# A change to a kernel

A Trainium2 kernel in raw Bass. Each change is traced through the code before it is run; then its result is given, and at the end why.

## The inputs

From the reference program:

~~~python
kernel_name = 'mk_decoder_postln_d1_seqx_r4_cb35d7'
~~~

The reference program's inputs, by name, type and shape:

~~~text
x: float32 [4, 1024, 256]
ctx_1024: float32 [4, 64, 256]
L0_attn_W_in: float32 [512, 256]
L0_attn_conv_w: float32 [256, 1, 5]
L0_attn_conv_b: float32 [256]
L0_attn_a_param: float32 [256]
L0_attn_W_out: float32 [256, 256]
L0_attn_ln_w: float32 [256]
L0_attn_ln_b: float32 [256]
L0_xattn_Wq: float32 [256, 256]
L0_xattn_Wk: float32 [256, 256]
L0_xattn_Wv: float32 [256, 256]
L0_xattn_gru_wih: float32 [768, 256]
L0_xattn_gru_whh: float32 [768, 256]
L0_xattn_gru_bih: float32 [768]
L0_xattn_gru_bhh: float32 [768]
L0_xattn_slot_norm_w: float32 [256]
L0_xattn_input_norm_w: float32 [256]
L0_ffn_gate_w: float32 [8, 256]
L0_ffn_expert_w: float32 [8, 256, 256]
~~~

## The kernel

This version passes the check below. Parts that the changes do not touch are left out, as marked.

~~~python
from contextlib import ExitStack
import concourse.bass as bass
from concourse import mybir
ALU = mybir.AluOpType
ACT = mybir.ActivationFunctionType
F32 = mybir.dt.float32
F32R = mybir.dt.float32r
I32 = mybir.dt.int32
AX_X = mybir.AxisListType.X
P = 128
BANK = 512
EPS_LN = 1e-5
EPS_RMS = 1e-6
EPS_ATTN = 1e-6
B = 4
ITERS = 3
RSQRT_SEED = 0x5F3759DF
PASSES = ((0, 0), (1, 0), (0, 1))
def decoder_layer(nc, x, xT, ctxT, vecs, w_inT, w_outT, wq, wkT, wvT, wihT, whhT, gateT, expertT,
                  lnw, lnb, ident_in, order_in, out, x1_dram):
    TOK, D = x.shape
    M = ctxT.shape[1] // B
    T = TOK // B
    C = D // P
    J = T // BANK
    TJ = BANK // P
    NT = T // P
    G3 = wihT.shape[1]
    E = gateT.shape[1]
    K = 5
    HALO = K // 2
    V_CB, V_A, V_SN, V_IN, V_BIH, V_BHH = K, K + 1, K + 2, K + 3, K + 4, K + 7
    NV = K + 10
    STEPS = ITERS * B
    U = J * C
# ... lines 36 to 39 left out
    CW = P + NS
    NTL = TOK // P + E - 1
    TG = 3
# ... lines 43 to 45 left out
    assert C == 2 and J == 2 and TJ == 4 and 2 * M == P and vecs.shape[2] == NV
# ... lines 47 to 58 left out
    with root:
        def space(stack, side=None):
            def sb(name, shape, dt=F32):
                return stack.enter_context(nc.sbuf_tensor(name, shape, dt, side=side))
            return sb
        def sem(name):
            return root.enter_context(nc.semaphore(name))
        sb = space(root)
        psum = root.enter_context(nc.psum_tensor("psum", [P, 8, BANK], F32))
# ... lines 68 to 70 left out
        early_lo = sba("early_lo", [P, C * B * T + 2 * C * HALO])
        alias.close()
        slots = [sb("slots_hi", [P, C, B, T], F32R), sb("slots_lo", [P, C, B, T], F32R)]
        sb("slots_end", [P, 2 * C * HALO])
        full = sb("slots_full", [P, C, B, T])
        gru = sb("gru", [P, 2 * B, BANK])
        vec = sb("vec", [P, C, NV])
        ident = sb("ident", [P, P])
# ... lines 79 to 85 left out
        s_hi, s_lo, sq_done, ssum_done = sem("s_hi"), sem("s_lo"), sem("sq_done"), sem("ssum_done")
        def col(c, i):
            return vec[:, c, i:i + 1]
# ... lines 89 to 117 left out
        x1_T, x1_ev, x1_hi, x1_lo = sem("x1_T"), sem("x1_ev"), sem("x1_hi"), sem("x1_lo")
        x1_rest, x1_low = sem("x1_rest"), sem("x1_low")
        x1_saved = [sem(f"x1_saved_{i}") for i in range(2)]
        cx_in, kv_in, wq_in, w2_in, w4_in = sem("cx_in"), sem("kv_in"), sem("wq_in"), sem("w2_in"), sem("w4_in")
# ... lines 122 to 131 stand in the diff
        r_mm, hn_mm, xn_mm, z_mm = sem("r_mm"), sem("hn_mm"), sem("xn_mm"), sem("z_mm")
        r_act, z_act, n_act, t_dve, t2_dve = sem("r_act"), sem("z_act"), sem("n_act"), sem("t_dve"), sem("t2_dve")
        d_pool, e_dve, s_dve = sem("d_pool"), sem("e_dve"), sem("s_dve")
        ss_hi, ss_lo, ss_mm, ss_ln, rstd_done = (
# ... lines 136 to 142 left out
        route, rank_mm, dest_step, send_set = (
            sem("route"), sem("rank_mm"), sem("dest_step"), sem("send_set"))
        row_out = [sem(f"row_out_{g}") for g in range(5)]
        tab, base_set, more_set = sem("tab"), sem("base_set"), sem("more_set")
# ... lines 147 to 192 left out
        R_B, Z_B, HN_B, XN_B, S_B = 0, 2, 4, 5, 6
        PAIRS = ITERS * 2
        QU = 2 * U
        NB = 2 * J
        LAST = PAIRS - 1
        UL = QU * LAST
        ew = full[:, :, 0:2, :].rearrange("p c b t -> p c (b t)")
        GROUPS = ((0, NT), (NT, NT), (2 * NT, NT), (3 * NT, TJ), (3 * NT + TJ, TJ))
        NGRP = len(GROUPS)
        BANK_OF = (6, 7, 6, 7, 6, 7, 6, 7, 6, 7, 6, 6, 7, 6, 7, 6, 7, 6, 7, 7, 6, 7, 6, 7, 7, 6, 7, 6, 7, 6, 4, 5)
# ... lines 203 to 247 left out
        def blk(j):
            return slice(j * BANK, (j + 1) * BANK)
        def seq(k, h):
            return 2 * (k % 2) + h
        def place(q):
            return q // U, (q // C) % J, q % C
        def block_of(i):
            return i // J, blk(i % J)
        def square_sum(f, m):
            return ssb[:, (NB * f + m) % 2, :]
# ... lines 258 to 286 left out
        a_cnt, a_full, a_ends, a_first, a_from, a_rise = (
            sbg(f"soon_{name}", [P, E]) for name in ("cnt", "full", "ends", "first", "from", "rise"))
        a_passed = sbg("soon_passed", [P, NSOON, E])
        a_exp, a_row = sbg("soon_exp", [P, NSOON]), sbg("soon_row", [P, NSOON])
        a_base, a_off = sbg("soon_base", [P, NSOON], I32), sbg("soon_off", [P, NSOON], I32)
        ring.close()
# ... lines 293 to 299 stand in the diff
            return v_ih[b // 2][:, b % 2, w, :]
        HG = G3 // 2
        BM = B * M
        CT = C * T
        H_AT, L_AT = 2 * CT, 2 * CT
        def matrix(flat, at_col, n):
            return flat[:, at_col:at_col + C * n].rearrange("p (c n) -> p c n", c=C)
        def by_tokens(v):
            return v.rearrange("p j (t d) -> p j t d", d=D)
        xF = [matrix(early_hi, CT, T), matrix(early_hi, H_AT + CT, T)]
        cvs = [matrix(early_lo, CT, T), full[:, :, B - 1, :]]
        val = matrix(early_lo, L_AT + CT, T + 2 * HALO)
        fourth = early_hi[:].rearrange("p (c b t) -> p c b t", c=C, b=B)[:, :, B - 1, :]
        xts = [by_tokens(xt[:].rearrange("p (j t) d -> p j (t d)", j=J)), by_tokens(full[:, :, 1, :])]
# ... lines 314 to 324 stand in the diff
        GB, VB, OB = 0, 2, 4
        TBS = (6, 7, 0, 1)
        MB = 2
        TAPS = K - 1
        H2 = NT // 2
# ... lines 330 to 332 left out
        def turn_bank(i):
            return TBS[i % 4] if i < H2 * (B - 1) else TBS[i % 2]
        def value_bank(i):
            return TBS[i % 2] if i < B else VB + i % 2
        def half(h):
            return slice(h * M, (h + 1) * M)
        def cols_of(j):
            return slice(j * BANK, (j + 1) * BANK)
        def tiles(j):
            return slice(j * TJ, (j + 1) * TJ)
        with nc.Block() as block:
            @block.sync
            def _(sp):
# ... lines 346 to 358 left out
                def save(b):
                    for j in range(J):
                        sp.wait_ge(x1_ev, H2 * b + H2 // J * (j + 1))
                        sp.dma_start(x1_f[:, :, b, cols_of(j)], full[:, :, b, cols_of(j)]).then_inc(x1_saved[b // 2], 16)
                sp.dma_start(wi[:, :, D:2 * D], chunks(w_inT)[:, :, D:2 * D]).then_inc(v1_in, 16)
                sp.dma_start(xF[0][:, :, cols_of(0)], xT_v[:, :, 0, cols_of(0)]).then_inc(x_in[0], 16)
                sp.dma_start(vec[:], vecs).then_inc(vec_in, 16)
                sp.dma_start(xF[0][:, :, cols_of(1)], xT_v[:, :, 0, cols_of(1)]).then_inc(xh_in, 16)
                sp.dma_start(wi[:, :, 0:D], chunks(w_inT)[:, :, 0:D]).then_inc(g1_in, 16)
                sp.dma_start(whh_r, chunks(whhT)).then_inc(w2_in, 16)
                sp.dma_start(ident[:], ident_in).then_inc(consts_in, 16)
# ... lines 370 to 407 left out
                sp.wait_ge(ss_mm, NB * (PAIRS - 2))
                sp.wait_ge(ss_lo, NB * (PAIRS - 2))
                sp.wait_ge(ssum_done, NB * (PAIRS - 2))
                for i in range(2):
                    sp.wait_ge(x1_saved[i], 16 * NB)
                for i in range(NB + 2):
# ... lines 414 to 417 left out
                for i in range(NB + 2, 2 * NB):
# ... lines 419 to 446 left out
            def _(act):
                def values(b, c):
# ... lines 449 to 451 left out
                    for j in range(J):
                        act.wait_ge(val_mm, J * n + j + 1)
                        act.activation(val[:, c, HALO + j * BANK:HALO + (j + 1) * BANK],
                                       psum[:, VB + j, :], ACT.Copy).then_inc(val_ev, 1)
# ... lines 456 to 458 left out
                    act.activation(cvs[b % 2][:, c, :], val[:, c, 0:T], ACT.Identity, bias=col(c, V_CB),
                                   scale=col(c, 0)).then_inc(tap_act, 1)
                    if b > 1:
                        act.wait_ge(out_mm, NT * (b - 1))
                    for j in range(J):
                        act.wait_ge(gate_mm, J * n + j + 1)
                        act.activation(gates[:, b % 2, c, cols_of(j)], psum[:, GB + j, :],
                                       ACT.Sigmoid).then_inc(gate_ev, 1)
                def window(w):
# ... lines 468 to 476 left out
                    act.activation(rss[:, lo:hi], rss[:, lo:hi], ACT.Exp, scale=-0.5).then_inc(ln_act, 1)
                def first_rows(b):
                    act.wait_ge(off1, b + 1)
                    for t in range(NT):
                        act.activation(res[:, b % 2, t, :], res[:, b % 2, t, :], ACT.Identity,
                                       bias=nms[:, 0, t:t + 1], scale=rss[:, 0, t:t + 1]).then_inc(n1_done, 1)
                def second_rows(b, lo=0, hi=NT):
                    act.wait_ge(off2, b + 1)
                    for t in range(lo, hi):
                        act.activation(res[:, b % 2, t, :], res[:, b % 2, t, :], ACT.Identity,
                                       bias=nms[:, 1, t:t + 1], scale=rss[:, 1, t:t + 1]).then_inc(n2_done, 1)
                def row_roots(b):
                    act.wait_ge(ms_step, 2 * b + 2)
                    act.activation(rrs[:, b], rrs[:, b], ACT.Ln, bias=epsc[:, 0:1]).then_inc(rr_act, 1)
                    act.wait_ge(rr_act, 2 * b + 1)
                    act.activation(rrs[:, b], rrs[:, b], ACT.Exp, scale=-0.5).then_inc(rr_act, 1)
                def context_squares():
# ... lines 494 to 500 stand in the diff
                        for c in range(C):
                            act.activation(w[:, c, :], w[:, c, :], ACT.Copy, scale=col(c, V_IN)).then_inc(kv_scaled, 1)
                    act.wait_ge(ctx_ms, 1)
                    act.preload_act_table_set("natural_log_exp_and_others")
                    act.activation(crs, psum[:, TBS[1], 0:BM], ACT.Ln, bias=epsc[:, 0:1]).then_inc(ctx_act, 1)
                    act.wait_ge(ctx_act, 1)
                    act.activation(crs, crs, ACT.Exp, scale=-0.5).then_inc(ctx_act, 1)
                def keys_values():
                    for c in range(C):
                        act.wait_ge(k_mm, c + 1)
                        act.activation(kT[:, c, :], psum[:, TBS[c], 0:BM], ACT.Copy, scale=SCALE).then_inc(k_ev, 1)
                    for c in range(C):
                        act.wait_ge(v_mm, c + 1)
                        twice = psum[:, OB + c, 0:BM].rearrange("p (b h m) -> p b h m", b=B, h=1).broadcast_to(
                            [P, B, 2, M])
                        act.activation(v_sb[:, c], twice, ACT.Copy).then_inc(v_ev, 1)
# ... lines 517 to 526 stand in the diff
                    act.wait_ge(vp_mm, i + 1)
                    act.activation(vp(0, b)[:, h * HG:(h + 1) * HG], psum[:, value_bank(i), 0:HG],
                                   ACT.Copy).then_inc(vp_hi, 1)
                def value_low(i):
                    b, h = i // 2, i % 2
                    act.wait_ge(vp_sub, i + 1)
                    act.activation(vp(1, b)[:, h * HG:(h + 1) * HG], psum[:, value_bank(i), 0:HG],
                                   ACT.Copy).then_inc(vp_lo, 1)
                def new_slots(b, lo=0, hi=H2):
                    if b == B - 1:
                        act.wait_ge(add_done, NT * B)
                    for q in range(lo, hi):
                        i = H2 * b + q
                        tok_cols = slice(2 * q * P, 2 * (q + 1) * P)
                        turned = psum[:, turn_bank(i), :].rearrange("p (c n) -> p c n", c=C)
                        act.wait_ge(x1_T, 2 * i + 2)
# ... lines 543 to 550 stand in the diff
                        act.wait_ge(x1_rest, i + 1)
                        act.activation(slots[1][:, :, b, tok_cols],
                                       psum[:, turn_bank(i), :].rearrange("p (c n) -> p c n", c=C),
                                       ACT.Copy).then_inc(x1_low, 1)
                def spread_roots(f, bank):
# ... lines 556 to 558 left out
                    act.activation(pair_banks(inv), psum[:, bank:bank + J, :], ACT.Copy,
                                   scale=float(D)).then_inc(rstd_done, 1)
# ... lines 561 to 564 left out
                def first_normaliser():
# ... lines 566 to 568 left out
                    act.activation(inv[:], inv[:], ACT.Exp, scale=-1.0).then_inc(d_rd, 1)
# ... lines 570 to 622 left out
                new_slots(2, 0, H2 // 2)
                first_normaliser()
                new_slots(2, H2 // 2, H2)
                window(6)
                row_roots(3)
                def ss_high(f, m):
                    n = NB * (f - 2) + m
# ... lines 630 to 632 left out
                    act.activation(ssp[0][:, n % 2, :], square_sum(f, m), ACT.Copy).then_inc(ss_hi, 1)
                def rms(f):
                    act.wait_ge(ss_mm, NB * (f - 1))
                    act.wait_ge(attn_done, f)
                    act.preload_act_table_set("natural_log_exp_and_others")
                    act.activation(pair_banks(inv), psum[:, S_B:S_B + J, :], ACT.Ln,
                                   bias=epsc[:, 0:1]).then_inc(ss_ln, 1)
                    act.wait_ge(ss_ln, f - 1)
                    act.activation(inv[:], inv[:], ACT.Exp, scale=-0.5).then_inc(rstd_done, 1)
# ... lines 642 to 646 left out
                def normaliser(f):
                    act.wait_ge(d_mm, f + 1)
                    act.preload_act_table_set("natural_log_exp_and_others")
                    act.activation(pair_banks(inv), psum[:, S_B:S_B + J, :], ACT.Ln,
                                   bias=epsc[:, 1:2]).then_inc(d_ln, 1)
                    act.wait_ge(d_ln, f + 1)
                    act.activation(inv[:], inv[:], ACT.Exp, scale=-1.0).then_inc(d_rd, 1)
                    act.preload_act_table_set("sigmoid_and_others")
                def r_gate(k, q):
                    c, u = q % C, QU * k + q
                    act.wait_ge(r_mm, u + 1)
                    if u > 2:
                        act.wait_ge(s_dve, u - 2)
                    act.activation(X(u), psum[:, R_B + u % 2, :], ACT.Sigmoid,
                                   bias=brz[:, c, 0:1]).then_inc(r_act, 1)
                def n_gate(k, q):
                    c, u = q % C, QU * k + q
                    act.wait_ge(t2_dve, u + 1)
                    act.activation(X(u), X(u), ACT.Tanh, bias=col(c, V_BIH + 2)).then_inc(n_act, 1)
                def z_gate(k, q):
                    c, u = q % C, QU * k + q
                    act.wait_ge(z_mm, u + 1)
                    if u > 2:
                        act.wait_ge(s_dve, u - 2)
                    act.activation(Z(u), psum[:, Z_B + u % 2, :], ACT.Sigmoid,
                                   bias=brz[:, c, 1:2]).then_inc(z_act, 1)
                def squares(k, m):
                    h, j = m // J, m % J
                    act.wait_ge(s_dve, QU * k + C * (m + 1))
                    act.wait_ge(ssum_done, NB * k + m)
                    act.activation(sqb[:], full[:, :, seq(k, h), blk(j)], ACT.Square).then_inc(sq_done, 1)
# ... lines 678 to 690 left out
                def copy_turned(i):
# ... lines 692 to 694 left out
                    act.activation(wT[:, i % TG].rearrange("p c n -> p (c n)"), turned(i),
                                   ACT.Copy).then_inc(turn_ev, 1)
                def inverse(p):
# ... lines 698 to 701 left out
                    act.activation(rs3[:, r, t], rs3[:, r, t], ACT.Exp, scale=-0.5).then_inc(rs_done, 1)
                def normalise(p):
# ... lines 704 to 708 left out
                    for t in range(tiles_of.start, tiles_of.stop):
                        i = TG * g + t
                        act.activation(og[:, i % (4 * TG), :], expert_out(i), ACT.Identity,
                                       bias=nm3[:, r, t:t + 1], scale=rs3[:, r, t:t + 1]).then_inc(out_ready, 1)
                        if g < NE and t < TG - 1 and TG * g + 6 + t < NSOON:
                            copy_turned(TG * g + 6 + t)
                act.wait_ge(bias_set, C)
# ... lines 716 to 729 left out
                spread_roots(1, S_B)
# ... lines 731 to 804 left out
                for q, (first, second, third, fourth) in enumerate((
# ... lines 806 to 852 left out
            def _(pool):
                def add_bias(b):
                    for q in range(H2):
                        j, a = 2 * q // TJ, 2 * q % TJ
                        part = xts[b][:, j, a:a + 2, :]
                        pool.wait_ge(res_done, H2 * b + q + 1)
                        bias = lb[:].rearrange("p (a d) -> p a d", a=1).broadcast_to([P, 2, D])
                        pool.tensor_tensor(part, part, bias, ALU.add).then_inc(xb_done, 1)
                def scale_context():
# ... lines 862 to 875 stand in the diff
                    pool.memset(mean_h[h][:, other].bitcast(F32), 0.0).then_inc(consts_set, 1)
                pool.memset(mean_f[:], 1.0 / D)
                pool.memset(val[:, :, 0:HALO], 0.0).then_inc(consts_set, 1)
                pool.memset(val[:, :, HALO + T:], 0.0).then_inc(consts_set, 1)
                pool.memset(epsc[:, 0:1], EPS_RMS).then_inc(consts_set, 1)
                pool.memset(epsc[:, 1:2], EPS_ATTN).then_inc(consts_set, 1)
                pool.memset(epsc[:, 2:3], EPS_LN).then_inc(consts_set, 1)
# ... lines 883 to 902 stand in the diff
                    u = QU * k + q
                    pool.wait_ge(n_act, u + 1)
                    if u == 1:
# ... lines 906 to 908 left out
                    pool.tensor_tensor(DF(u), full[:, c, seq(k, h), blk(j)], X(u), ALU.subtract).then_inc(d_pool, 1)
                def add_squares(k, m):
                    n = NB * k + m
# ... lines 912 to 917 left out
                def low(k, m, c):
                    h, j = m // J, m % J
                    b = seq(k, h)
                    pool.wait_ge(s_hi, NB * k + m + 1)
                    last = pool.tensor_tensor(slots[1][:, c, b, blk(j)], full[:, c, b, blk(j)],
                                              slots[0][:, c, b, blk(j)].bitcast(F32), ALU.subtract)
                    if c == C - 1:
                        last.then_inc(s_lo, 1)
                def add_x1(i):
                    b, cols = block_of(i)
                    pool.wait_ge(x1_in3[i % 2], 16 * (i // 2 + 1))
                    pool.wait_ge(s_dve, UL - QU + C * (i + 1))
                    pool.tensor_tensor(full[:, :, b, cols], full[:, :, b, cols], x1b[:, i % 2],
# ... lines 931 to 962 left out
                def eye_columns():
                    for c in range(C):
                        pool.tensor_copy(eyeg[:, c, 0:P], ident[:]).then_inc(rc_set, 1)
# ... lines 966 to 1010 left out
                for g, (t0, n) in enumerate(GROUPS):
# ... lines 1012 to 1016 left out
            def _(pe):
                def project(b, lo=0, hi=C):
                    pe.wait_ge(x_in[b % 2], 16 * (b // 2 + 1))
                    for c in range(lo, hi):
                        n = C * b + c
                        for bank, done, free, at_col in ((VB, val_mm, val_ev, D + c * P), (GB, gate_mm, gate_ev, c * P)):
                            if n == 0 and bank == GB:
                                pe.wait_ge(g1_in, 16)
                            for j in range(J):
                                if n == 0 and bank == VB and j == 1:
# ... lines 1027 to 1029 left out
                                for k in range(C):
                                    last = pe.matmul(psum[:, bank + j, :], wi[:, k, at_col:at_col + P],
                                                     xF[b % 2][:, k, cols_of(j)], start=k == 0, stop=k == C - 1)
                                last.then_inc(done, 1)
                def output(b):
                    pe.wait_ge(scanned, C * b + C)
                    for t in range(NT):
                        q = t // 2
                        if t % 2 == 0 and H2 * b + q > 1:
                            pe.wait_ge(res_done, H2 * b + q - 1)
                        if b == 1 and t == 0:
                            pe.wait_ge(v_ev, C)
                        for k in range(C):
                            last = pe.matmul(psum[:, OB + q % 2, (t % 2) * D:(t % 2 + 1) * D],
                                             gates[:, b % 2, k, t * P:(t + 1) * P], wo[:, k, :],
                                             start=k == 0, stop=k == C - 1)
                        last.then_inc(out_mm, 1)
                def transposes(b, lo=0, hi=NT):
                    if b == 0:
                        pe.wait_ge(gate_ev, J * C * B)
                        pe.wait_ge(fold_ev, C)
                        pe.wait_ge(vp_lo, B)
                    for t in range(lo, hi):
                        i = H2 * b + t // 2
                        pe.wait_ge(n2_done, NT * b + t + 1)
                        if t % 2 == 0 and H2 <= i < 3 * H2:
                            pe.wait_ge(x1_low, i - 3)
                        if t % 2 == 0 and i >= 3 * H2:
                            pe.wait_ge(x1_hi, i - 3 if i < 3 * H2 + 2 else i - 1)
                        for c in range(C):
                            at_col = c * D + (t % 2) * P
                            last = pe.matmul(psum[:, turn_bank(i), at_col:at_col + P],
                                             res[:, b % 2, t, c * P:(c + 1) * P], ident[:], is_transpose=True,
                                             start=t % 2 == 0 and c == 0, stop=b > 1, skip_group_check=True)
                        last.then_inc(x1_T, 1)
                def low_parts(b):
# ... lines 1066 to 1072 stand in the diff
                    pe.wait_ge(ctx_sq, 1)
                    for c in range(C):
                        last = pe.matmul(psum[:, TBS[1], 0:BM], mean_f[:], kT[:, c, :], start=c == 0, stop=c == C - 1)
                    last.then_inc(ctx_ms, 1)
                def keys_and_values():
                    pe.wait_ge(ctx_n, C)
                    pe.wait_ge(kv_scaled, 2 * C)
                    pe.wait_ge(res_done, H2)
                    for banks, w, done in ((TBS, wk_r, k_mm), ((OB, OB + 1), wv_r, v_mm)):
                        for c in range(C):
                            for k in range(C):
                                last = pe.matmul(psum[:, banks[c], 0:BM], w[:, k, c * P:(c + 1) * P], cx[:, k, :],
                                                 start=k == 0, stop=k == C - 1)
                            last.then_inc(done, 1)
                def folded():
                    pe.wait_ge(k_ev, C)
                    pe.wait_ge(wq_in, 16)
                    for c in range(C):
                        for k in range(C):
                            last = pe.matmul(psum[:, TBS[c], 0:BM], wq_r[:, k, c * P:(c + 1) * P], kT[:, k, :],
                                             start=k == 0, stop=k == C - 1)
                        last.then_inc(fold_mm, 1)
                def value_input(i):
                    b, h = i // 2, i % 2
                    if i == 0:
                        pe.wait_ge(v_ev, C)
                        pe.wait_ge(fold_ev, C)
                        pe.wait_ge(w4_in, 16)
                        pe.wait_ge(neg_set, 1)
# ... lines 1102 to 1105 left out
                    for k in range(C):
                        last = pe.matmul(psum[:, value_bank(i), 0:HG], v_sb[:, k, b].rearrange("p h m -> p (h m)"),
                                         wih_r[:, k, h * HG:(h + 1) * HG], start=k == 0, stop=k == C - 1)
                    last.then_inc(vp_mm, 1)
# ... lines 1110 to 1116 stand in the diff
                    if f == 0:
                        pe.wait_ge(vp_lo, 2 * B)
                    else:
                        pe.wait_ge(x1_hi, H2 * B)
                    for j in range(J):
                        for h in range(2):
# ... lines 1123 to 1144 stand in the diff
                        last = pe.matmul(psum[:, MB + j, :], ones_h[:].bitcast(F32), stack_f[:, cols_of(j)],
                                         start=True, stop=True)
                    last.then_inc(d_mm, 1)
                pe.wait_ge(v1_in, 16)
# ... lines 1149 to 1185 left out
                def mean_squares(f, m):
                    n = NB * (f - 2) + m
                    h, j = m // J, m % J
                    pe.wait_ge(ss_lo, n + 1)
                    if m == 0:
                        pe.wait_ge(d_ln, f)
                    for d in range(2):
                        last = pe.matmul(psum[:, S_B + j, :], mean_h[h][:], ssp[d][:, n % 2, :],
# ... lines 1194 to 1209 stand in the diff
                        for d in range(2):
                            last = pe.matmul(psum[:, S_B + j, :], ones_h[:], stack[d][:, blk(j)],
                                             start=d == 0, stop=d == 1)
                    last.then_inc(d_mm, 1)
                def gate_mean():
                    pe.wait_ge(gw_in, 16 * (C + 1))
                    pe.wait_ge(d_ln, PAIRS)
                    for c in range(C):
                        last = pe.matmul(psum[:, S_B, 0:E], mean_f[:], eyeg[:, c, P:P + E], start=c == 0, stop=c == C - 1)
                    last.then_inc(g_mean, 1)
                def token_tile(n):
# ... lines 1221 to 1237 left out
                    if n == 30:
                        pe.wait_ge(t_dve, UL + QU)
                    if n == 31:
                        pe.wait_ge(t2_dve, UL + QU)
                    tok_cols = slice((n % NT) * P, (n % NT + 1) * P)
                    for c in range(C):
                        last = pe.matmul(psum[:, BANK_OF[n], c * CW:(c + 1) * CW], full[:, c, b, tok_cols],
                                         eyeg[:, c, :], start=True, stop=True)
                    last.then_inc(tile_mm, 1)
                def ranks(g):
                    n = GROUPS[g][1]
                    pe.wait_ge(route, 7 * (g + 1))
                    if RANK_AFTER[g] is None:
                        pe.wait_ge(r_act, UL + QU - 1)
# ... lines 1252 to 1260 left out
                def unit(k, q, between=None):
                    h, j, c = place(q)
                    b, u = seq(k, h), QU * k + q
                    between = between or {}
                    def hidden(gate):
                        return [(wh[w][:, i, gate * D + c * P:gate * D + (c + 1) * P], slots[d][:, i, b, blk(j)])
                                for i in range(C) for w, d in PASSES]
                    def update(gate):
                        return [(vp(w, b)[:, gate * D + c * P:gate * D + (c + 1) * P],
                                 at[(2 * k + h) % 3][:, blk(j)]) for w in range(2)]
                    def run(bank, pairs, start=True, stop=True):
                        for i, (w, d) in enumerate(pairs):
                            last = pe.matmul(psum[:, bank, :], w, d, start=start and i == 0,
                                             stop=stop and i == len(pairs) - 1)
                        return last
                    if u > 1:
# ... lines 1277 to 1282 stand in the diff
                    run(R_B + u % 2, update(0), start=False).then_inc(r_mm, 1)
                    if "R" in between:
                        between["R"]()
                    if u > 0:
                        pe.wait_ge(t_dve, u)
                    else:
                        pe.wait_ge(res_done, H2 * B)
# ... lines 1290 to 1303 left out
                def turn(i):
# ... lines 1305 to 1309 left out
                    if i == 0:
                        pe.wait_ge(r_act, UL + QU)
# ... lines 1312 to 1316 left out
                    for c in range(C):
                        last = pe.transpose(turned(i)[:, c * P:(c + 1) * P],
                                            gat[:, i % (4 * TG), c * P:(c + 1) * P], ident[:])
                    last.then_inc(turn_mm, 1)
# ... lines 1321 to 1327 left out
                def expert(i, off):
                    pe.wait_ge(turn_ev, i + 1)
                    if i == 0:
                        pe.wait_ge(ew_in, 16)
                        pe.wait_ge(z_act, UL + QU - 1)
                    if i == 1:
                        pe.wait_ge(z_act, UL + QU)
# ... lines 1335 to 1340 left out
                    if i >= 6:
                        pe.wait_ge(out_ready, i - 5)
                    for c in range(C):
                        last = pe.matmul(expert_out(i), wT[:, i % TG, c, :], ew[:, c, bass.ds(off, D)],
# ... lines 1345 to 1352 stand in the diff
                    mean_squares(f, 1)
                unit(0, 0)
                unit(0, 1, {"R": lambda: transposes(B - 1, 0, TJ)})
                unit(0, 2, {"R": lambda: transposes(B - 1, TJ, NT)})
                unit(0, 3, {"R": lambda: spread(1, S_B)})
                first_scores(1, S_B)
# ... lines 1359 to 1424 left out
            def _(dve):
                def tap_step(b, c, i):
# ... lines 1427 to 1430 left out
                    dve.scalar_tensor_tensor(out=cvs[b % 2][:, c, :], in0=val[:, c, i + 1:i + 1 + T],
                                             scalar=col(c, i + 1), in1=cvs[b % 2][:, c, :], op0=ALU.mult,
# ... lines 1433 to 1446 left out
                def residual_part(b, q):
# ... lines 1448 to 1455 left out
                    dve.wait_ge(res_done, H2 * b + q + 1)
                    for t in (2 * q, 2 * q + 1):
                        dve.bn_stats(st6[:, t, :], res[:, b % 2, t, :]).then_inc(bn1, 1)
                    if q == H2 - 1:
# ... lines 1460 to 1462 left out
                def residual(b):
                    for q in range(H2):
# ... lines 1465 to 1478 left out
                def diagonal(b):
# ... lines 1480 to 1482 left out
                    eye = ident[:].rearrange("p (a n) -> p a n", a=1).broadcast_to([P, NT, P])
# ... lines 1484 to 1486 left out
                def lows(b, lo=0, hi=H2):
                    for q in range(lo, hi):
                        i = H2 * b + q
                        tok_cols = slice(2 * q * P, 2 * (q + 1) * P)
                        dve.wait_ge(x1_hi, i + 1)
                        dve.tensor_tensor(slots[1][:, :, b, tok_cols], full[:, :, b, tok_cols],
                                          slots[0][:, :, b, tok_cols].bitcast(F32), ALU.subtract).then_inc(x1_lo, 1)
                def second(b, lo=0, hi=J):
                    for j in range(lo, hi):
# ... lines 1496 to 1500 left out
                        dve.wait_ge(xb_done, H2 * b + H2 // J * (j + 1))
# ... lines 1502 to 1509 left out
                def hidden_parts():
# ... lines 1511 to 1513 left out
                    dve.tensor_tensor(wh[1][:], whh_r, wh[0][:].bitcast(F32), ALU.subtract).then_inc(wh_lo, 1)
                def add_biases():
                    for c in range(C):
                        dve.tensor_tensor(brz[:, c, :], vec[:, c, V_BIH:V_BIH + 2], vec[:, c, V_BHH:V_BHH + 2],
                                          ALU.add).then_inc(bias_set, 1)
                def first_tops():
                    dve.wait_ge(rstd_done, 1)
                    dve.wait_ge(score_mm, J)
# ... lines 1522 to 1531 left out
                def first_attention(h):
# ... lines 1533 to 1540 left out
                    dve.tensor_tensor(at[h][other, :], sc[mine, :], at[h][mine, :].bitcast(F32),
                                      ALU.subtract).then_inc(at_lo, 1)
# ... lines 1543 to 1595 left out
                def ss_low(f, m):
                    n = NB * (f - 2) + m
                    dve.wait_ge(ss_hi, n + 1)
                    dve.tensor_tensor(ssp[1][:, n % 2, :], square_sum(f, m), ssp[0][:, n % 2, :].bitcast(F32),
                                      ALU.subtract).then_inc(ss_lo, 1)
                def tops(f):
                    dve.wait_ge(rstd_done, f + 1)
                    dve.wait_ge(at_lo, 2 * f)
                    dve.wait_ge(score_mm, J * f + J)
# ... lines 1605 to 1609 left out
                def weights(f):
# ... lines 1611 to 1615 left out
                    dve.scalar_tensor_tensor(out=stack[1][:], in0=sc[:], scalar=small[:, 3:4],
                                             in1=stack[0][:].bitcast(F32), op0=ALU.mult,
                                             op1=ALU.subtract).then_inc(stack_lo, 1)
# ... lines 1619 to 1623 left out
                def spread_attention(f, h):
# ... lines 1625 to 1631 left out
                    dve.tensor_tensor(a[other, :], sc[mine, :], a[mine, :].bitcast(F32),
                                      ALU.subtract).then_inc(at_lo, 1)
# ... lines 1634 to 1647 left out
                def mix(k, q, between=None):
                    h, j, c = place(q)
                    u = QU * k + q
                    if k == LAST and q > 2:
                        dve.wait_ge(n_act, u + 1)
                        dve.tensor_tensor(DF(u), full[:, c, seq(k, h), blk(j)], X(u), ALU.subtract).then_inc(d_dve, 1)
# ... lines 1654 to 1659 left out
                    if q == 0 and k < 2:
                        dve.wait_ge(x1_saved[k], 16 * NB)
                    dve.tensor_tensor(Z(u), Z(u), DF(u), ALU.mult).then_inc(e_dve, 1)
                    dve.wait_ge(e_dve, u + 1)
                    dve.tensor_tensor(full[:, c, seq(k, h), blk(j)], X(u), Z(u), ALU.add).then_inc(s_dve, 1)
                def high(k, m):
                    h, j = m // J, m % J
                    dve.wait_ge(s_dve, QU * k + C * (m + 1))
                    dve.tensor_copy(slots[0][:, :, seq(k, h), blk(j)],
                                    full[:, :, seq(k, h), blk(j)]).then_inc(s_hi, 1)
# ... lines 1670 to 1673 left out
                def gate_centre():
                    dve.wait_ge(g_mean, 1)
                    gm = psum[:, S_B, 0:E].rearrange("p (a n) -> p a n", a=1).broadcast_to([P, C, E])
                    dve.tensor_tensor(eyeg[:, :, P:P + E], eyeg[:, :, P:P + E], gm, ALU.subtract).then_inc(g_set, 1)
# ... lines 1678 to 1721 left out
                def add_block(i):
                    b, cols = block_of(i)
                    dve.wait_ge(x1_in3[i % 2], 16 * (i // 2 + 1))
                    dve.wait_ge(s_dve, UL - QU + C * (i + 1))
                    dve.tensor_tensor(full[:, :, b, cols], full[:, :, b, cols], x1b[:, i % 2],
                                      ALU.add).then_inc(w_mid, 1)
                def add_half(c):
# ... lines 1729 to 1731 left out
                    dve.wait_ge(s_dve, UL + QU - 1 + c)
# ... lines 1733 to 2063 left out
~~~

## The check

Each version is built for the chip and then run in the instruction-level simulator with its race detector on. The run must end, and the outputs must be finite and agree with the reference within bounds. A version can fail by a data race, a semaphore race, a deadlock, NaN or inf, wrong values, a read of memory that it has not written, or a refusal by the build. The simulator fills memory that was never written with NaN and refuses most reads of bytes that still belong to an earlier tile.

## Change 1, to the kernel above

~~~diff
--- before.py
+++ after.py
@@ -122,10 +122,10 @@
         ctx_sq, ctx_ms, ctx_act, ctx_n = sem("ctx_sq"), sem("ctx_ms"), sem("ctx_act"), sem("ctx_n")
         kv_scaled, neg_set = sem("kv_scaled"), sem("neg_set")
         k_mm, k_ev, v_mm, v_ev = sem("k_mm"), sem("k_ev"), sem("v_mm"), sem("v_ev")
-        fold_mm, fold_ev, fold_hi, fold_lo = sem("fold_mm"), sem("fold_ev"), sem("fold_hi"), sem("fold_lo")
+        fold_mm, fold_ev = sem("fold_mm"), sem("fold_ev")
         vp_mm, vp_hi, vp_sub, vp_lo = sem("vp_mm"), sem("vp_hi"), sem("vp_sub"), sem("vp_lo")
         wh_hi, wh_lo = sem("wh_hi"), sem("wh_lo")
-        bias_set, fold_zero = sem("bias_set"), sem("fold_zero")
+        bias_set = sem("bias_set")
         score_mm, topped, exped, inverted = sem("score_mm"), sem("topped"), sem("exped"), sem("inverted")
         stack_hi, stack_lo, d_mm, d_ln, d_rd = sem("stack_hi"), sem("stack_lo"), sem("d_mm"), sem("d_ln"), sem("d_rd")
         attn_done, at_hi, at_lo = sem("attn_done"), sem("at_hi"), sem("at_lo")
@@ -293,7 +293,9 @@
         p2 = ExitStack()
         sb2 = space(p2, "right")
         wh = [sb2(f"w_hh{i}", [P, C, G3], F32R) for i in range(2)]
-        fold = [sb2(f"fold{i}", [P, C, B, 2 * M], F32R) for i in range(2)]
+        fold = sb2("fold", [P, C, B, M])
+        neg = sb2("neg", [P, P], F32R)
+        sb2("value_place", [P, 3 * C * B * M - P])
         v_ih = [sb2(f"v_ih_pair{i}", [P, 2, 2, G3], F32R) for i in range(2)]
         brz = sb2("brz", [P, C, 2])
         def vp(w, b):
@@ -314,11 +316,10 @@
         xts = xts + [xts[0], by_tokens(fourth)]
         whh_r = matrix(early_hi, 0, G3)
         crs = early_hi[:, C * G3:C * G3 + BM]
-        neg = fold[1][:, 1, 0:2, :].rearrange("p b m -> p (b m)")[:, M:3 * M]
         wih_r = gru[:, 0:3, :].rearrange("p r n -> p (r n)").rearrange("p (c n) -> p c n", c=C)
         v_sb = gru[:, 3:5, :].rearrange("p c (b h m) -> p c b h m", b=B, h=2)
         cx, wk_r, wv_r, wq_r = (matrix(early_lo, i * C * D, D) for i in range(4))
-        kT, fraw = matrix(early_lo, L_AT, BM), matrix(early_lo, L_AT + C * BM, BM)
+        kT = matrix(early_lo, L_AT, BM)
         pad = gru[:, 2 * B - 1, 0:ROW]
         in_res = res[:, 0].rearrange("p t d -> p (t d)")
         diag = [early_hi[:, CT:CT + T], early_hi[:, H_AT + CT:H_AT + CT + T], in_res[:, 0:T], in_res[:, T:2 * T]]
@@ -494,7 +495,7 @@
                     act.wait_ge(cx_in, 16)
                     act.activation(kT, cx, ACT.Square).then_inc(ctx_sq, 1)
                     act.wait_ge(consts_in, 80)
-                    act.activation(neg, ident[:], ACT.Copy, scale=-1.0).then_inc(neg_set, 1)
+                    act.activation(neg[:], ident[:], ACT.Copy, scale=-1.0).then_inc(neg_set, 1)
                 def context_scale():
                     act.wait_ge(kv_in, 32)
                     for w in (wk_r, wv_r):
@@ -517,10 +518,7 @@
                 def folded():
                     for c in range(C):
                         act.wait_ge(fold_mm, c + 1)
-                        for b in range(B):
-                            act.activation(fold[0][:, c, b, half(b % 2)], psum[:, TBS[c], b * M:(b + 1) * M],
-                                           ACT.Copy, scale=col(c, V_SN)).then_inc(fold_hi, 1)
-                        act.activation(fraw[:, c, :], psum[:, TBS[c], 0:BM], ACT.Copy,
+                        act.activation(fold[:, c].rearrange("p b m -> p (b m)"), psum[:, TBS[c], 0:BM], ACT.Copy,
                                        scale=col(c, V_SN)).then_inc(fold_ev, 1)
                 def value_high(i):
                     b, h = i // 2, i % 2
@@ -543,8 +541,6 @@
                         act.activation(full[:, :, b, tok_cols], turned, ACT.Copy).then_inc(x1_ev, 1)
                         act.activation(slots[0][:, :, b, tok_cols], turned, ACT.Copy).then_inc(x1_hi, 1)
                 def low_slots(b):
-                    if b == 0:
-                        act.wait_ge(fold_lo, B * C)
                     for q in range(H2):
                         i = H2 * b + q
                         tok_cols = slice(2 * q * P, 2 * (q + 1) * P)
@@ -862,14 +858,6 @@
                     pool.wait_ge(ctx_act, 2)
                     for c in range(C):
                         pool.tensor_tensor(cx[:, c, :], cx[:, c, :], crs, ALU.mult).then_inc(ctx_n, 1)
-                def folded_low():
-                    for c in range(C):
-                        pool.wait_ge(fold_ev, c + 1)
-                        pool.wait_ge(fold_hi, B * (c + 1))
-                        for b in range(B):
-                            pool.tensor_tensor(fold[1][:, c, b, half(b % 2)], fraw[:, c, b * M:(b + 1) * M],
-                                               fold[0][:, c, b, half(b % 2)].bitcast(F32),
-                                               ALU.subtract).then_inc(fold_lo, 1)
                 for h in range(2):
                     mine, other = half(h), half(1 - h)
                     pool.memset(mean_h[h][:, mine].bitcast(F32), 1.0 / D).then_inc(consts_set, 1)
@@ -883,20 +871,11 @@
                 pool.memset(pad[:, 0:D], 0.0).then_inc(pad_set, 1)
                 pool.memset(pad[:, D:D + 1], 1.0).then_inc(pad_set, 1)
                 pool.memset(pad[:, D + 1:ROW].bitcast(I32), SKIP).then_inc(pad_set, 1)
-                for i in range(2):
-                    for c in range(C):
-                        for b in range(B):
-                            if (i, c) != (1, 1) or b > 1:
-                                pool.memset(fold[i][:, c, b, half(1 - b % 2)].bitcast(F32), 0.0).then_inc(fold_zero, 1)
                 pool.wait_ge(consts_in, 80)
                 scale_context()
                 add_bias(0)
-                folded_low()
                 add_bias(1)
                 add_bias(2)
-                pool.wait_ge(vp_sub, 2 * B)
-                pool.wait_ge(x1_rest, 2 * H2)
-                pool.memset(neg.bitcast(F32), 0.0).then_inc(fold_zero, 2)
                 add_bias(3)
                 def difference(k, q):
                     h, j, c = place(q)
@@ -1066,7 +1045,7 @@
                     for q in range(H2):
                         i = H2 * b + q
                         pe.wait_ge(x1_hi, i + 1)
-                        pe.matmul(psum[:, turn_bank(i), :].rearrange("p (c n) -> p c n", c=C), neg,
+                        pe.matmul(psum[:, turn_bank(i), :].rearrange("p (c n) -> p c n", c=C), neg[:],
                                   slots[0][:, :, b, 2 * q * P:2 * (q + 1) * P], start=False, stop=True,
                                   skip_group_check=True).then_inc(x1_rest, 1)
                 def context_square():
@@ -1110,7 +1089,7 @@
                 def value_rest(i):
                     b, h = i // 2, i % 2
                     pe.wait_ge(vp_hi, i + 1)
-                    pe.matmul(psum[:, value_bank(i), 0:HG], neg, vp(0, b)[:, h * HG:(h + 1) * HG],
+                    pe.matmul(psum[:, value_bank(i), 0:HG], neg[:], vp(0, b)[:, h * HG:(h + 1) * HG],
                               start=False, stop=True, skip_group_check=True).then_inc(vp_sub, 1)
                 def spread(f, bank):
                     pe.wait_ge(diag_done, 2 * f + 2)
@@ -1123,22 +1102,19 @@
                             last = pe.matmul(psum[:, bank + j, :], mean_h[h][:].bitcast(F32),
                                              diag[2 * f + h][:, cols_of(j)], start=h == 0, stop=h == 1)
                     last.then_inc(rr_mm, 1)
+                def half_scores(f, bank):
+                    for j in range(J):
+                        for c in range(C):
+                            for h in range(2):
+                                b = seq(f, h)
+                                last = pe.matmul(psum[half(h), bank + j, :], fold[:, c, b, :],
+                                                 full[:, c, b, cols_of(j)], start=c == 0, stop=c == C - 1)
+                        last.then_inc(score_mm, 1)
                 def first_scores(f, bank):
-                    pe.wait_ge(fold_lo, B * C)
-                    pe.wait_ge(fold_zero, 2 * B * C)
-                    pe.wait_ge(x1_hi, 2 * H2 * (f + 1))
-                    if f == 0:
-                        pe.wait_ge(x1_low, 2 * H2)
-                    else:
-                        pe.wait_ge(x1_lo, 2 * H2)
+                    pe.wait_ge(fold_ev, C)
+                    pe.wait_ge(x1_ev, 2 * H2 * (f + 1))
                     pe.wait_ge(rstd_done, f + 1)
-                    for j in range(J):
-                        todo = [(h, c, w, d) for h in range(2) for c in range(C) for w, d in PASSES]
-                        for i, (h, c, w, d) in enumerate(todo):
-                            b = 2 * f + h
-                            last = pe.matmul(psum[:, bank + j, :], fold[w][:, c, b, :], slots[d][:, c, b, cols_of(j)],
-                                             start=i == 0, stop=i == len(todo) - 1)
-                        last.then_inc(score_mm, 1)
+                    half_scores(f, bank)
                 def first_sums():
                     pe.wait_ge(stack_lo, 1)
                     for j in range(J):
@@ -1194,16 +1170,9 @@
                                          start=h == 0 and d == 0, stop=h == 1 and d == 1)
                     last.then_inc(ss_mm, 1)
                 def scores(f):
-                    pe.wait_ge(s_hi, NB * (f - 1))
-                    pe.wait_ge(s_lo, NB * (f - 1))
+                    pe.wait_ge(s_dve, QU * (f - 1))
                     pe.wait_ge(ss_ln, f - 1)
-                    for j in range(J):
-                        todo = [(h, c, w, d) for h in range(2) for c in range(C) for w, d in PASSES]
-                        for i, (h, c, w, d) in enumerate(todo):
-                            b = seq(f, h)
-                            last = pe.matmul(psum[:, S_B + j, :], fold[w][:, c, b, :], slots[d][:, c, b, blk(j)],
-                                             start=i == 0, stop=i == len(todo) - 1)
-                        last.then_inc(score_mm, 1)
+                    half_scores(f, S_B)
                 def sums(f):
                     pe.wait_ge(stack_lo, f + 1)
                     for j in range(J):
@@ -1277,6 +1246,13 @@
                         pe.wait_ge(r_act, u - 1)
                     else:
                         pe.wait_ge(x1_hi, H2 * (B - 1) - 1 + u)
+                    if u == 0:
+                        pe.wait_ge(x1_low, 2 * H2)
+                    if u == QU:
+                        pe.wait_ge(x1_lo, 2 * H2)
+                    if q == 0 and k > 1:
+                        pe.wait_ge(s_hi, NB * (k - 1))
+                        pe.wait_ge(s_lo, NB * (k - 1))
                     run(R_B + u % 2, hidden(0), stop=False)
                     if q % U == 0:
                         pe.wait_ge(at_lo, 2 * k + h + 1)
@@ -1345,8 +1321,6 @@
                                          start=c == 0, stop=c == C - 1)
                     last.then_inc(y_mm, 1)
                 pe.wait_ge(wh_lo, 1)
-                pe.wait_ge(fold_lo, B * C)
-                pe.wait_ge(fold_zero, 2 * B * C)
                 pe.wait_ge(vp_lo, 2 * B)
                 def first_squares(f):
                     mean_squares(f, 0)
~~~

### Trace

1. The diff in order.
   - Semaphores `fold_hi`, `fold_lo`, `fold_zero` go.
   - `fold` becomes one F32 buffer `[P, C, B, M]`. `neg` becomes its own F32R buffer, with filler `value_place`. `fraw` goes.
   - ACT writes `neg[:]` and makes one `fold` copy per c.
   - `low_slots(0)` loses its `fold_lo` wait.
   - Pool loses `folded_low`, the zero memsets, and the `vp_sub`/`x1_rest` waits.
   - PE uses `neg[:]`. New `half_scores` reads `fold` and `full` and writes 64-partition halves of a bank.
   - `first_scores` and `scores` wait on `x1_ev`/`s_dve`. `unit` gains the waits on `x1_low`, `x1_lo`, `s_hi`, `s_lo`.
   - Two waits before `first_squares` go.

2. Sizes. M=64, C=2, B=4. The old fold pair was 2·2·4·128 = 2048 elements per partition. The new layout is 512 + 128 + (3·512 − 128 = 1408) = 2048. `v_ih_pair` and everything behind it keep their addresses, and the new names share no bytes with each other.

3. Is `fold` fully written under the new name? For c=0,1 ACT executes `fold[:, c].rearrange("p b m -> p (b m)")`, 256 columns from `psum[:, TBS[c], 0:BM]`, scaled by `col(c, V_SN)`, and raises `fold_ev` to 2. `first_scores` waits `fold_ev, C`. All 512 elements are written before the first read. The same `fold_ev` still releases the TBS banks in `transposes(0)` and `value_input(0)`.

4. Is `neg` written before `value_rest` and `low_parts`? ACT writes all 128 columns and raises `neg_set`. `value_input(0)` waits for it on PE, ahead of `value_rest`. `transposes(0)` waits `vp_lo`, which follows the value matmuls, and `low_parts` waits `x1_hi`, which follows those transposes. Nothing clears `neg` now, which is harmless because no score reads those bytes any more.

5. Operands of `half_scores`. The stationary operand is `fold[:, c, b, :]`, F32 [128, 64]. The moving operand is `full[:, c, b, cols]`, F32 [128, 512]. The output is `psum[0:64]` or `psum[64:128]`, 512 fp32, exactly one bank. Both inputs are fp32, as in `token_tile`. A column start of 64 lies on a quadrant boundary.

6. Does the second group's `start` destroy the first? The order for one j is c0h0 (start), c0h1 (start), c1h0, c1h1. The Trainium skill's PSUM page states that a first matmul clears bits only over its bank and the quadrants it writes, and that groups in different quadrants are independent. h=0 occupies quadrants 0–1 and h=1 quadrants 2–3, so c1 accumulates correctly in both. `score_mm` rises on c1h1. The TensorE page says matmuls complete in program order, so the h=0 half is complete as well. This closes.

7. Same numbers? Formerly batch b's columns sat in `half(b % 2)` and the other half was zero. `seq(f, h) = 2*(f % 2) + h` has parity h, so rows h·64..h·64+63 still hold batch h's scores. For f=0,1 it equals the old `2*f + h`. The fp32 product replaces the three-pass split of the same values.

8. Is `full` ready? NT=8, H2=4. For f=0 the wait is `x1_ev` ≥ 8, for f=1 it is 16. `new_slots` raises it once per pair of tiles after writing `full`, four per batch, in batch order. For `scores(f)` the wait is `s_dve` ≥ 8(f−1): f=2 needs 8, the end of pair 0, which wrote b=0,1 and which f=2 reads; f=5 needs 32, the end of pair 3, which wrote b=2,3. Counts match.

9. Can `full` be overwritten while PE reads it? DVE waits `score_mm, J*f + J` in `tops(f)` (`J` for the first) before the attention that `r_mm` of pair f needs via `at_lo`. `mix` of that pair therefore writes after the score reads. `add_x1` for a block waits for that block's last `s_dve` of the pair, later still.

10. Are slot reads in `unit` still ordered? u=0 reads both slots of b=0 and waits `x1_hi` ≥ 11 and `x1_low` ≥ 8, the eight writes of `low_slots(0)` and `(1)`. u=8 reads b=2 and waits `x1_lo` ≥ 8. The eighth `lows` step itself waited `x1_hi` ≥ 16, so the high slots are covered although the `x1_hi` wait left `first_scores`. For k=2, q=0 the wait is `s_hi`, `s_lo` ≥ 4; for k=5 it is 16, pairs 0..3. Those equal the thresholds that stood in `scores(k)`. Each wait sits ahead of `run(...hidden(0)...)`.

11. Did the moved `s_lo` wait also protect Pool's read of `full` in `low` from `mix` two pairs later? Yes, and it still does: `unit(k,0)` waits `s_lo`, then gives `r_mm`, then `r_act`, and the chain through `n_act` precedes `mix`'s write. The overwrite stays ordered.

12. `low_slots(0)` without `fold_lo`. It writes over part of `early_lo`, where `kT`, `cx`, `wk_r`, `wv_r`, `wq_r` lay; the unseen layout lines do not matter if the readers are done. ACT waited `fold_mm` itself, so PE's reads of `kT` and `wq_r` and the earlier ones are complete. Pool's `cx` write is ordered through `ctx_n` and PE. `fraw`, the only buffer the removed wait guarded alone, no longer exists.

13. Pool without its waits. `add_bias(3)` has `res_done` per part. Pool's later `DF(u)` writes into `gru` wait `n_act`, reached only after PE's `value_input` reads of `wih_r` and `v_sb`. No order is lost there.

14. PSUM banks. `first_scores` still waits `rstd_done, f + 1`, after ACT read the spread bank. `spread(0)` waits `vp_lo` 8 and `spread(1)` waits `x1_hi` 16, so their banks were drained. `scores` keeps `ss_ln, f - 1`.

15. Deadlock? Each moved wait sits later on PE than before, with the same producers. The `x1_ev` and `s_dve` waits are met no later than the waits they replace. No cycle forms. References to removed names in unprinted lines cannot be checked.

16. The riskiest new access is the interleaved pair of open groups in one bank. The slice `psum[half(h), bank + j, :]` keeps them in separate quadrants. No printed line gives a failure, so the forecast is a pass, with some doubt left to the group check.

Verdict before the run: it passes the check (chance of passing: 85 in 100).

### Result

The version passed the check. It also gave the right result on a Trainium2 chip.

## Why change 1 passed

A near version failed with a data race:

~~~text
RaceCondition: Single-core race (core 0)
WRITE(soon_cnt) without proper synchronization with prior op READ(v_ih_pair1) which is PE instruction #1525, but this WRITE is only synchronized with PE instructions through #1507.
Prior Instruction I-4323 :  PE Matmult out=[dt.float32@psum_set+2560:[[4096, 128], [1, 512]]] in=[dt.float32r@at2_set+512:[[1024, 128], [1, 512]], dt.float32r@v_ih_pair1_set+2816:[[3072, 128], [1, 128]]] start_tensor_calc=False stop_tensor_calc=True tile_size=(128, 128) tile_position=(0, 0)  update:S[xn_mm]++1
[cut]
~~~

From that version to this one:

~~~diff
--- before.py
+++ after.py
@@ -296,4 +296,5 @@
         fold = sb2("fold", [P, C, B, M])
         neg = sb2("neg", [P, P], F32R)
+        sb2("value_place", [P, 3 * C * B * M - P])
         v_ih = [sb2(f"v_ih_pair{i}", [P, 2, 2, G3], F32R) for i in range(2)]
         brz = sb2("brz", [P, C, 2])
@@ -1246,4 +1247,11 @@
                     else:
                         pe.wait_ge(x1_hi, H2 * (B - 1) - 1 + u)
+                    if u == 0:
+                        pe.wait_ge(x1_low, 2 * H2)
+                    if u == QU:
+                        pe.wait_ge(x1_lo, 2 * H2)
+                    if q == 0 and k > 1:
+                        pe.wait_ge(s_hi, NB * (k - 1))
+                        pe.wait_ge(s_lo, NB * (k - 1))
                     run(R_B + u % 2, hidden(0), stop=False)
                     if q % U == 0:
~~~

The easiest break is the layout. `fold` shrinks, and the bytes behind it are reused later by other buffers, such as `soon_cnt`. The line `sb2("value_place", [P, 3 * C * B * M - P])` pads the region: 512 + 128 + 1408 = 2048 elements per partition, the size of the old pair of `fold` buffers. So `v_ih_pair` keeps its old addresses.

The near version lacks this filler. Its message reports a write of `soon_cnt` against a PE read of `v_ih_pair1` by the matmul that updates `xn_mm`. The write was ordered with PE only through #1507, and the read is #1525. Without the filler, `v_ih_pair` starts 1408 elements (5632 bytes) away from its old place, and `soon_cnt` overlaps bytes that PE still reads. The ordering of the `soon_*` writes was evidently made for the old placement; those lines are left out.

The near version also lacks the slot waits in `unit`. The message does not exercise them. They replace the waits that left `first_scores` and `scores`, and stand before `run(R_B + u % 2, hidden(0), stop=False)`, the first slot read.

The score groups hold because `psum[half(h), bank + j, :]` puts them in separate quadrants, and the skill's PSUM page calls such groups independent.

The trace in hindsight. The forecast was right. Step 2 decided the layout by its count of 2048 elements, though it did not say what would overlap otherwise. Step 10 closed the moved slot waits with correct counts: 8 at u=0, 8 at u=8, 4 at k=2, 16 at k=5. Step 16 named the PSUM groups as the riskiest access; the near run points to the layout instead. Step 12 rested on left-out layout lines, and step 13 on the left-out definition of `DF`. The pass settles the doubt about the group check and about removed names in unprinted lines.

To carry over. When a buffer shrinks in a region whose bytes are later reused under other names, check whether the buffers behind it move, and whether the later writers wait for the last readers at the new addresses.
